# A change to a kernel

A Trainium2 kernel in raw Bass. Each change is traced through the code before it is run; then its result is given, and at the end why.

## The inputs

From the reference program:

~~~python
kernel_name = 'mk_recurrent_d1_jaxref_r8_3ea9d3'
~~~

The reference program's inputs, by name, type and shape:

~~~text
L0_attn_x: float32 [4, 512, 128]
L0_attn_Wq: float32 [8, 128, 128]
L0_attn_Wk: float32 [8, 128, 128]
L0_attn_Wv: float32 [8, 128, 128]
L0_ffn_ln_g: float32 [128]
L0_ffn_ln_b: float32 [128]
L0_ffn_w_qkv: float32 [3072, 128]
L0_ffn_w_lo: float32 [128, 1024]
L0_ffn_rt_q: float32 [2, 128]
L0_ffn_rt_kv: float32 [2, 128]
L0_ffn_qnorm_g: float32 [2, 128]
L0_ffn_cnorm_g: float32 [2, 128]
L0_ffn_null_kv: float32 [2, 2, 16, 1, 64]
L0_ffn_w_q: float32 [2, 1024, 128]
L0_ffn_w_kv: float32 [2, 2048, 128]
L0_ffn_w_out: float32 [2, 128, 1024]
~~~

## The kernel

This version passes the check below. Parts that the changes do not touch are left out, as marked.

~~~python
from contextlib import ExitStack
import numpy as np
import concourse.bass as bass
from concourse import mybir
P = 128
B, N, D = 4, 512, 128
BLK = N // P
NB = B * BLK
HA = 8
DH = 64
H = 16
PAIRS = H // 2
W = 64
NW = N // W
ON_ACT = (3, 4)
WQ = NW - 1
G = 2
NQ, NKV = 32, 128
NITER = 20
CTX = N - W
KV_W0 = 2
KV_ROWS = (WQ - KV_W0) * B * G
Q_ROWS = WQ * B * G
Q_AT = 64
NEG = -1.0e30
TAKEN = -3.0e38
EPS = [max(4.0 * 0.7**i, 0.03) for i in range(NITER + 1)]
LOWEST = -87.33655
SCALE = DH**-0.5
UNITS = 4
F32 = mybir.dt.float32
BF16 = mybir.dt.bfloat16
ALU = mybir.AluOpType
ACT = mybir.ActivationFunctionType
AX = mybir.AxisListType
def kv_row(w, g, b):
    return (w - KV_W0) * G * B + g * B + b
def q_row(w, g, b):
    return w * G * B + g * B + b
def shape_constants():
# ... lines 41 to 48 left out
    c["cos"] = np.tile(cos.T, (P // (DH // 2), 1))
    c["sin"] = np.tile(sin.T, (P // (DH // 2), 1))
    q, odd = np.arange(P)[:, None] % W, np.arange(P)[:, None] // W == 1
# ... lines 52 to 72 left out
    c["eps"] = np.tile(np.stack([1.0 / e, e]).astype(f)[None], (P, 1, 1))
    c["iota"] = np.tile(np.arange(1, P + 1, dtype=f), (P, 1))
# ... lines 75 to 78 left out
CONSTS = ["ident", "causal", "cos", "sin", "window", "rmask", "rinvk", "half", "eps", "iota", "own", "fold"]
def build(nc, dram, out):
    ctx = ExitStack()
    with ctx:
        def sb(name, shape, dt=F32):
            return ctx.enter_context(nc.sbuf_tensor(name, shape, dt))
        def sem(name):
            return ctx.enter_context(nc.semaphore(name))
# ... lines 87 to 115 left out
        NK = sb("NK", [P, G, H])
        NV = sb("NV", [H, G, D])
        gscr = sb("gscr", [P, D])
        RS = sb("RS", [P, CTX])
        RU = sb("RU", [P, CTX])
        RE = sb("RE", [P, CTX])
# ... lines 122 to 134 left out
        EARLY = 14848
        early = sb("early", [P, EARLY])
        STAGE = 13824
        stage = sb("stage", [P, STAGE])
        def part(region, at, shape):
            size = int(np.prod(shape))
            names = "abcdef"[:len(shape)]
            v = region[:, at:at + size]
            if len(shape) == 1:
                return v, at + size
            spec = f"p ({' '.join(names)}) -> p {' '.join(names)}"
            return v.rearrange(spec, **{n: s for n, s in zip(names, shape)}), at + size
        o = 0
        xnT, o = part(early, o, [B, N])
        xlnT, o = part(early, o, [B, N])
        wqk, o = part(early, o, [2, 2, PAIRS // 2, P])
        wv, o = part(early, o, [PAIRS, P])
        bo, o = part(early, o, [PAIRS, D])
        dead_in_b = o
        GA, o = part(early, o, [HA, D])
        wvT, o = part(early, o, [HA, D])
        after_b = o
        wqk_in, o = part(early, o, [PAIRS, 2, 2, 2, DH // 2])
        assert o <= EARLY, o
        o = 0
        xn = sT[:].rearrange("p b (k d) -> p (b k) d", d=D)
# ... lines 161 to 174 left out
        co, o = part(stage, o, [G * PAIRS, D])
        assert o <= STAGE, o
        stats = sb("stats", [P, NB, 6])
        mv = sb("mv", [P, NB, 2])
        var3 = sb("var3", [P, 3, NB])
        rs3 = sb("rs3", [P, 3, NB])
        tmp3 = sb("tmp3", [P, 3, NB])
        o = 0
        yT, o = part(stage, o, [2, N])
        vN, o = part(stage, o, [2, BLK, D])
        simA, o = part(stage, o, [2, 3, N])
        assert o <= before_routed, o
        end_of_a = o
        o = 0
        pB, o = part(stage, o, [2, NW, P])
        pTB, o = part(stage, o, [NW, P])
        vS, o = part(stage, o, [2, BLK, P])
        vB, o = part(stage, o, [2, BLK, P])
        assert o <= before_routed, o
        o = routed_weights
        rc, o = part(stage, o, [2, 2, N])
        rs, o = part(stage, o, [2, 2, N])
        axB, o = part(stage, STAGE - 2 * N, [2, N])
        rot, o = part(early, 0, [2, 2, N])
        qkT, o = part(early, after_b, [2, 2, 2, N])
        assert o <= EARLY, o
        nmB = sb("nmB", [P, 2, NW])
        rsB = sb("rsB", [P, 2, NW])
        riB = sb("riB", [P, NW])
        o = 0
        qsel, o = part(early, o, [G, B, 2 * P])
        pC, o = part(early, o, [3, 4, P])
        U, o = part(early, o, [WQ, H, NQ])
        assert o <= dead_in_b - PAIRS * D, o
        OHQ, o = part(early, dead_in_b, [NB, P])
        assert o <= after_b, o
        axC, o = part(early, after_b, [H, WQ, NQ])
        pTC, o = part(early, o, [2, 4 * P])
        assert o <= EARLY, o
        o = 0
        oT, o = part(stage, o, [B, BLK, G, W])
        OHS, o = part(stage, o, [2, BLK, P])
        oN, o = part(stage, o, [2, BLK, D])
        sN, o = part(stage, o, [2, BLK, D])
        assert o <= routed_weights, o
        o = routed_weights
        XN, o = part(stage, o, [6, D])
# ... lines 222 to 225 left out
        res, o = part(stage, o, [NB, D])
        assert o <= STAGE, o
        nsC = sb("nsC", [P, G, B, WQ + 1, 4])
        nmC = sb("nmC", [P, 3, 4])
# ... lines 230 to 236 left out
        ps = ctx.enter_context(nc.psum_tensor("ps", [P, 8, N], F32))
# ... lines 238 to 278 left out
        sim_out = [sem("sim_a"), sem("sim_b")]
        vB_out = sem("vB_out")
        vB_in = sem("vB_in")
        vS_zero = sem("vS_zero")
        vS_in = sem("vS_in")
# ... lines 284 to 287 left out
        pT_in = sem("pT_in")
        ax_out = sem("ax_out")
# ... lines 290 to 329 left out
        N_CONST = len(CONSTS) - 1 + 7
        def at_least(eng, s, n):
            if not isinstance(n, int) or n > 0:
                eng.wait_ge(s, n)
        def sweep(eng, n, body):
            body(0, True, False)
            with eng.Fori(1, n - 1) as i:
                body(i, False, False)
            body(n - 1, False, True)
        def sequences(eng, body):
            body(0, 0, 0, None)
            for g in range(G):
                if g > 0:
                    body(g, 0, g * B, (g - 1, B - 1, g * B - 1))
                with eng.Fori(1, B) as b:
                    body(g, b, b + g * B, (g, b - 1, b + (g * B - 1)))
        LAST = (G - 1, B - 1, G * B - 1)
        A_STEPS = [[(m, m * P, m * P, (m + 1) * P) for m in range(BLK)],
# ... lines 348 to 350 left out
        J_GA, J_WV, J_XNT, J_XLNT, J_END = 0, 2, 4, 8, 12
        STEP_HEADS = NITER // UNITS
        NU = B * PAIRS
        NG = NU // 2
        PLACED = 2 * 2 * 16
# ... lines 356 to 382 left out
            def place(j, qk, a):
                sp.wait_ge(rot_in, 2 * (2 * j + qk + 1))
                for f in range(2):
                    for h in range(2):
                        at, to = W * a + DH // 2 * h, DH * h + DH // 2 * f
                        sp.dma_start(qkT[to:to + DH // 2, j % 2, qk, a, :],
                                     rot[at:at + DH // 2, qk, f, :]).then_inc(qk_placed[qk][a], 16)
# ... lines 390 to 401 left out
        def _(pool):
# ... lines 403 to 423 left out
            for i, t in enumerate((nkb, nvb)):
                for hf in range(2):
                    rows = slice(hf * DH, (hf + 1) * DH)
                    pool.drain()
                    for g in range(G):
                        flat = t[rows, g].rearrange("p a b -> p (a b)")
                        last = pool.tensor_copy(flat[:, hf::H + 2], nkv[rows, i, g, :])
            last.then_inc(s_null, 1)
            pool.drain()
# ... lines 433 to 435 left out
            def head(h):
                at_least(pool, y_out, 4 * h)
                pool.tensor_copy(gscr[:], GA[:, h, :]).then_inc(g_loaded, 1)
# ... lines 439 to 448 left out
            def add(s):
                k, qk = s % 2, s % 2
                pool.wait_ge(sT_in, 2 if s == 0 else B)
                pool.wait_ge(roped, s + 1)
                if s >= 2:
                    for a in range(2):
                        pool.wait_ge(qk_placed[qk][a], PLACED * (s // 2))
                for f in range(2):
                    to, a, b = rot[:, k, f, :], rc[:, k, f, :], rs[:, k, 1 - f, :]
                    if qk == 1:
                        to = to.rearrange("p (r i t) -> p i r t", r=2, t=W)
                        a, b = (v.rearrange("p (i r t) -> p i r t", r=2, t=W) for v in (a, b))
                    pool.tensor_tensor(to, a, b, (ALU.subtract, ALU.add)[f]).then_inc(rot_in, 1)
            def shifted(u):
                pool.wait_ge(vB_in, u + 1)
                if u >= 2:
                    pool.wait_ge(ax_out, 2 * (u - 1))
                pool.tensor_copy(vS[0:W, u % 2], vB[0:W, u % 2])
                pool.drain()
                pool.tensor_copy(vS[W:P, u % 2, 1:BLK], vB[W:P, u % 2, 0:BLK - 1]).then_inc(vS_in, 1)
                pool.drain()
            def pick_columns(b):
                if b == 0:
                    pool.wait_ge(qcode_in, 1)
                for j in range(BLK):
                    for g in range(G):
                        r = g * B + b
                        t = pool.tensor_scalar(OHQ[:, b * BLK + j, g * W:(g + 1) * W], iota[:, 0:W],
                                               qcode[:, j, r:r + 1], None, ALU.is_equal)
                t.then_inc(ohq_in, 1)
            add(0)
            pool.drain()
            pool.wait_ge(pv_done, B)
            pool.memset(vS[W:P, :, 0, :], 0.0).then_inc(vS_zero, 1)
            pool.drain()
            add(1)
            shifted(0)
            add(2)
            add(3)
            for u in range(NU):
                if u + 1 < NU:
                    shifted(u + 1)
                if u + 4 < NU:
                    add(u + 4)
                if u < B:
                    pick_columns(u)
            pool.wait_ge(qsel_in, B)
            def onehots(g, b, it, k):
                at_least(pool, gx_out, it * 6 + k - 1)
                col = (k + 1 - KV_W0) * G * B + g * B
                pool.tensor_copy(kvcol[:, k % 2, :].unsqueeze(2), kvcode[:, :, bass.ds(b + col, 1)])
                pool.drain()
                for c in range((k + 3) // 2):
                    t = pool.tensor_scalar(OH[:, k % 2, c, :], iota[:], kvcol[:, k % 2, c:c + 1],
                                           None, ALU.is_equal)
                t.then_inc(oh_in, 1)
            def sequence(g, b, it, before):
                onehots(g, b, it, 1)
                onehots(g, b, it, 2)
                for k in range(3, 6):
                    onehots(g, b, it, k)
                    if k == 3 and not before:
                        pool.wait_ge(loc_in, B)
                        pool.memset(oT[:], 0.0).then_inc(oT_zero, 1)
# ... lines 513 to 520 left out
        def _(pe):
            def bank(i, n=1):
                return ps[:, i] if n == 1 else ps[:, i:i + n]
            def job(k):
                at_least(pe, prep_in, k - 3)
                return bank(4 + k % 4)
            def product(to, j, lhs, rhs):
                for k in range(4):
                    h = 8 * (j // 2) + 2 * k + j % 2
                    rows = slice(DH * (h % 2), DH * (h % 2 + 1))
                    t = pe.matmul(to[:, k * D:(k + 1) * D], lhs[rows, h // 2, :], rhs[rows, h // 2, :],
                                  start=True, stop=True)
                return t
# ... lines 534 to 575 left out
            def clear_sums(b):
                pe.matmul(bank(b), identb[:], zerob[:], start=True, stop=False)
            for b in range(B - 1):
                clear_sums(b)
            def a_y(h, b, jobs=0):
                u = 4 * h + b
                pe.wait_ge(g_loaded, h + 1)
                at_least(pe, v_in, u)
                if jobs:
                    pe.wait_ge(w_in, min(jobs, W_W2C + W2C_IN_A))
                pe.matmul(bank(7), gscr[:], xnT[:, b, :], start=True, stop=True).then_inc(y_out, 1)
            def a_v(h, b):
                u = 4 * h + b
                pe.wait_ge(y_in, u + 1)
                for k in range(BLK):
                    t = pe.matmul(ps[:, 7, k * D:(k + 1) * D], xnT[:, b, k * P:(k + 1) * P],
                                  wvT[:, bass.ds(h, 1), :].rearrange("p o d -> p (o d)"), start=True, stop=True)
                t.then_inc(v_out, 1)
            def a_scores(h, b, s):
                u = 4 * h + b
                if s == 0:
                    pe.wait_ge(y_in, u + 1)
                if s == 0:
                    at_least(pe, diag_in, u)
                else:
                    at_least(pe, relu_in, 2 * u + s - 2)
                for m, at, q0, q1 in A_STEPS[s]:
                    t = pe.matmul(ps[:, 4 + s, at:at + q1 - q0], xnT[:, b, m * P:(m + 1) * P],
                                  yT[:, b % 2, q0:q1], start=True, stop=True)
                t.then_inc(sc_out, 1)
            def a_sums(h, b, s):
                u = 4 * h + b
                if s == 0:
                    pe.wait_ge(v_in, u + 1)
                    pe.wait_ge(diag_in, u + 1)
                else:
                    pe.wait_ge(relu_in, 2 * u + s)
                for m, at, q0, q1 in A_STEPS[s]:
                    t = pe.matmul(ps[:, b, q0:q1], vN[:, b % 2, m, :], simA[:, b % 2, s, at:at + q1 - q0],
                                  start=False, stop=False, skip_group_check=True)
                return t
            def weights(job, prior):
                pe.wait_ge(v_in, prior)
                at_least(pe, w_in, job)
                if job == 0:
                    pe.wait_ge(s_wc, 64)
                if job == W_NULL:
                    pe.wait_ge(s_null, 1)
                    for g in range(G):
                        for p in range(PAIRS):
                            pe.matmul(ps[:, 7, g * H:(g + 1) * H], cq[:, g * PAIRS + p, :], nkb[:, g, p, :],
                                      start=(p == 0), stop=(p == PAIRS - 1))
                        for p in range(PAIRS):
                            t = pe.matmul(ps[0:H, 7, P * (g + 1):P * (g + 2)], nvb[:, g, p, :],
                                          co[:, g * PAIRS + p, :], start=(p == 0), stop=(p == PAIRS - 1))
                else:
                    t = product(bank(7), job - W_W2C, cv, co)
                t.then_inc(w_out, 1)
            def score_weights(job, prior):
# ... lines 635 to 638 left out
                for k in range(4):
                    for j, i in ((job, 7), (job + 1, 3)):
                        h = 8 * (j // 2) + 2 * k + j % 2
                        rows = slice(DH * (h % 2), DH * (h % 2 + 1))
                        t = pe.matmul(ps[:, i, k * D:(k + 1) * D], cq[rows, h // 2, :], ck[rows, h // 2, :],
                                      start=True, stop=True)
                        if k == 3:
                            t.then_inc(w_out, 1)
            def close(b):
                pe.matmul(bank(b), identb[:], zerob[:], start=False, stop=True).then_inc(pv_done, 1)
            def b_project(s):
                j, qk = divmod(s, 2)
                b, p = divmod(2 * j, PAIRS)
                if s > 0:
                    pe.wait_ge(roped, s)
                for f in range(2):
                    t = pe.matmul(bank(f), wqk[:, qk, f, p // 2, :], xlnT[:, b, :], start=True, stop=True)
                t.then_inc(qk_out, 1)
            a_y(0, 0)
            a_v(0, 0)
            def head(h, first, last):
                for b in range(UNITS):
                    nh, nb = (h, b + 1) if b < UNITS - 1 else (h + 1, 0)
                    more = not (last and b == UNITS - 1)
                    at = W_W2C + 2 * b
                    jobs = (at, at + 1) if last and 2 * b < W2C_IN_A else ()
                    ready = (0, 4, 6, 8)[b] if first else 0
                    a_scores(h, b, 0)
                    if b > 0:
                        a_sums(h, b - 1, 2)
                    elif not first:
                        a_sums(h - 1, UNITS - 1, 2)
                    if last and b > 0:
                        close(b - 1)
# ... lines 673 to 684 left out
                    if first:
                        if b == 0:
                            score_weights(0, prior=4 * h + b + 2)
                    elif jobs and more:
                        weights(jobs[0], prior=4 * h + b + 2)
                    elif more:
                        a_v(nh, nb)
                    a_scores(h, b, 2)
                    a_sums(h, b, 1)
                    if jobs and more:
                        weights(jobs[1], prior=4 * h + b + 2)
                    if first and b < UNITS - 1:
                        score_weights(2 * b + 2, prior=4 * h + b + 2)
                    if first and b == UNITS - 1:
                        weights(W_NULL, prior=4 * h + b + 2)
            sweep(pe, HA, head)
            b_project(1)
            a_sums(HA - 1, UNITS - 1, 2)
            close(UNITS - 1)
            def code_columns():
                pe.wait_ge(codes, 1)
                for c in range(4):
                    n = min(P, CTX - c * P)
                    pe.transpose(ps[0:n, 4, c * KV_ROWS:(c + 1) * KV_ROWS], RE[0:KV_ROWS, c * P:c * P + n],
                                 ident[0:KV_ROWS, 0:KV_ROWS])
                rows = slice(Q_AT, Q_AT + Q_ROWS)
                pe.transpose(ps[:, 5, 0:Q_ROWS], qhalf[rows, :], ident[rows, rows]).then_inc(code_out, 1)
            def b_values(u):
                b, p = divmod(u, PAIRS)
                if u == 0:
                    pe.wait_ge(sT_in, UNITS - 1)
                if u >= 2:
                    pe.wait_ge(pT_in, 2 * (u - 1))
                for k in range(BLK):
                    t = pe.matmul(ps[:, 2, k * P:(k + 1) * P], xlnT[:, b, k * P:(k + 1) * P],
                                  wv[:, p, :], start=True, stop=True)
                t.then_inc(vB_out, 1)
            def b_scores(u):
                if u > 0:
                    pe.wait_ge(exp_in, 2 * u)
                for h in range(2):
                    pe.matmul(bank(4 + h), identb[:], windowb[:], start=True, stop=True)
                j, a = divmod(u, 2)
                for qk in range(2):
                    pe.wait_ge(qk_placed[qk][a], PLACED * (j + 1))
                qT, flat = qkT[:, j % 2, 0, a, :], qkT[:, j % 2, 1, a, :]
                kT = flat.rearrange("p (r i t) -> p r i t", r=2, t=W)
                for i in range(BLK):
                    for h, odd in ((0, 0), (1, 1), (0, 1), (1, 0)):
                        rows = slice(DH * h, DH * (h + 1))
                        w = 2 * i + odd
                        if odd or i == 0:
                            keys = kT[rows, :, i, :]
                        else:
                            keys = flat[rows, W * i:W * (i + 4)].rearrange("p (c t) -> p c t", t=W)[:, 0:4:3, :]
                        to = ps[W * odd:W * (odd + 1), 4 + h, i * P:(i + 1) * P]
                        t = pe.matmul(to.rearrange("p (c t) -> p c t", t=W), qT[rows, W * w:W * (w + 1)], keys,
                                      start=False, stop=True, skip_group_check=True)
                        if i == BLK - 1:
                            t.then_inc(sim_out[h], 1)
            def b_turn_probs(u):
                pe.wait_ge(vB_in, min(u + 2, NU))
                if u > 0:
                    pe.wait_ge(pT_in, 2 * u)
                for h in range(2):
                    pe.wait_ge(norm_in, 2 * u + h + 1)
                    for i in range(BLK):
                        t = pe.transpose(ps[:, 2 + h, i * P:(i + 1) * P], pB[:, u % 2, BLK * h + i, :], ident[:])
                    t.then_inc(pT_out, 1)
            def b_mix(u):
                pe.wait_ge(pT_in, 2 * (u + 1))
                pe.wait_ge(vS_in, u + 1)
                if u > 0:
                    pe.wait_ge(ax_in, u)
                for i in range(BLK):
                    for odd in range(2):
                        w = 2 * i + odd
                        for h in range(2):
                            rows = slice(DH * h, DH * (h + 1))
                            t = pe.matmul(ps[rows, 6, W * w:W * (w + 1)], (vB if odd else vS)[:, u % 2, i, rows],
                                          pTB[:, BLK * h + i, W * odd:W * (odd + 1)], start=True, stop=True)
                            if w == NW - 1:
                                t.then_inc(ax_out, 1)
            def b_out(u):
                b, p = divmod(u, PAIRS)
                if p == 0 and b > 0:
                    pe.wait_ge(loc_in, b)
                pe.wait_ge(ax_in, u + 1)
                pe.matmul(bank(7), bo[:, p, :], axB[:, u % 2, :], start=(p == 0), stop=(p == PAIRS - 1)).then_inc(out_done, 1)
            def pick_queries(b):
                pe.wait_ge(ohq_in, b + 1)
                if b < 2:
                    pe.wait_ge(roped, NU)
                else:
                    pe.wait_ge(qsel_in, b - 1)
                for j in range(BLK):
                    t = pe.matmul(ps[:, b % 2, j * P:(j + 1) * P], xhat[:, b * BLK + j, :],
                                  OHQ[:, b * BLK + j, :], start=True, stop=True)
                t.then_inc(qsel_out, 1)
            def late_weights(n):
                for j in (n, n + 1):
                    pe.wait_ge(w_in, W_W2C + max(j - 1, W2C_IN_A))
                    product(bank(6 + j % 2), j, cv, co).then_inc(w_out, 1)
            pe.wait_ge(v_in, UNITS * HA)
            b_values(0)
            code_columns()
            late_weights(0)
            late_weights(2)
            b_project(2)
            late_weights(4)
            late_weights(6)
            b_project(3)
            pe.wait_ge(qcode_in, 1)
            pe.wait_ge(w_in, W_W2C + 8)
            pe.wait_ge(vS_zero, 1)
            for u in range(NU):
                b_scores(u)
                if u > 0:
                    b_turn_probs(u - 1)
                if u > 1:
                    b_out(u - 2)
                if u > 0:
                    b_mix(u - 1)
                if u + 1 < NU:
                    b_values(u + 1)
                if u + 4 < NU:
                    b_project(u + 4)
                elif u + 2 >= NU:
                    at = 2 * (u + 2 - NU)
                    pick_queries(at)
                    pick_queries(at + 1)
            end = NU - 1
            pe.wait_ge(exp_in, 2 * NU)
            def gather(b, it, k):
                at_least(pe, xt_in, it * 6 + k)
                if k > 0:
                    at_least(pe, oh_in, it * 5 + k)
                n = 1 if k == 0 else (k + 3) // 2
                for c in range(n):
                    onehot = ident[:] if k == 0 else OH[:, k % 2, c, :]
                    t = pe.matmul(ps[:, 4, 0:D], onehot,
                                  xhat[:, bass.ds(b * BLK + c, 1), :].rearrange("p o d -> p (o d)"),
                                  start=(c == 0), stop=(c == n - 1))
                t.then_inc(gx_out, 1)
            def turn(it, k):
                at_least(pe, xn_in, it * 6 + k + 1)
                pe.transpose(ps[:, 4, P:2 * P], XN[:, k, :], ident[:]).then_inc(xt_out, 1)
            def expand(g, b, it, s):
                if s > 1:
                    at_least(pe, (u_act, u_dve)[s % 2], it * 4 + s // 2)
                elif s == 0:
                    at_least(pe, cout_in, it - 1)
                for i in range(2):
                    t = pe.matmul(ps[:, s % 2, i * WQ * NQ:(i + 1) * WQ * NQ], G2[:, g * H + 2 * s + i, :],
                                  qsel[:, g, bass.ds(b, 1), NQ:].rearrange("p o n -> p (o n)"),
                                  start=True, stop=True)
                t.then_inc(u_out, 1)
            def nulls():
                for g in range(G):
                    for b in range(B):
                        for hf in range(2):
                            n = min(P, (WQ - 4 * hf) * NQ)
                            at = (g * B * 2 + b * 2 + hf) * H
                            t = pe.matmul(ps[0:n, 5, at:at + H], qsel[:, g, b, NQ + hf * P:NQ + hf * P + n], NK[:, g, :],
                                          start=True, stop=True)
                t.then_inc(null_out, 1)
            def scores(it, w):
                k, n = max(w - 1, 0), (W if w == 0 else P)
                pe.wait_ge(xt_in, it * 6 + k + 1)
                if w == 0:
# ... lines 855 to 857 left out
                    at_least(pe, cexp_in, it * WQ)
                elif w >= 3:
                    pe.wait_ge(cexp_in, it * WQ + w - 2)
                for hg in range(4):
# ... lines 862 to 865 left out
            def turn_probs(it, w):
                pe.wait_ge(cnorm_in, it * WQ + w + 1)
                at_least(pe, cpT_in, it * WQ + w)
                for hg in range(4):
                    t = pe.transpose(ps[:, 3, hg * P:(hg + 1) * P], pC[:, w % 3, hg, :], ident[:])
                t.then_inc(cpT_out, 1)
            def mix(it, w):
                n = W if w == 0 else P
                pe.wait_ge(cpT_in, it * WQ + w + 1)
                at_least(pe, cax_in, it * WQ + w)
                pe.matmul(ps[:, 2, :], XN[0:n, max(w - 1, 0), :], pTC[0:n, w % 2, :],
                          start=True, stop=True).then_inc(cax_out, 1)
            def null_probs(it):
                pe.wait_ge(pn16_in, it + 1)
                for w in range(WQ):
                    t = pe.matmul(ps[0:H, 1, 256 + w * NQ:256 + (w + 1) * NQ],
                                  pn16[:, 4 * w:4 * w + 4, :].rearrange("p a b -> p (a b)"), fold[:],
                                  start=True, stop=True)
                t.then_inc(pnT_out, 1)
            def project(g, it, part):
                if part == 0:
                    pe.wait_ge(cax_in, it * WQ + WQ)
                for h in range(part * H // 2, (part + 1) * H // 2):
                    pe.matmul(ps[:, 0, 0:WQ * NQ], W2C[:, g * H + h, :],
                              axC[:, h].rearrange("p w q -> p (w q)"), start=(h == 0), stop=False)
                if part == 1:
                    pe.wait_ge(pnT_in, it + 1)
                    pe.matmul(ps[:, 0, 0:WQ * NQ], NV[:, g, :], pnT[:], start=False, stop=True).then_inc(cout_out, 1)
# ... lines 894 to 950 left out
            sequences(pe, sequence)
            def turn_back(b, early=True, late=True):
                at_least(pe, ft_in, 3 * b)
                if early:
# ... lines 955 to 967 left out
            def spread(b):
                pe.wait_ge(ft_in, 3 * b + 3)
                at_least(pe, y_ready, b)
                for j in range(BLK):
                    to = slice(j * P, (j + 1) * P)
                    pe.matmul(ps[:, 5, to], OHS[:, b % 2, j, :], oN[:, b % 2, j, :], start=True, stop=False)
                    t = pe.matmul(ps[:, 5, to], loc[:, b, to], ident[:], start=False, stop=True)
                t.then_inc(fin_out, 1)
# ... lines 976 to 995 left out
        def _(act):
# ... lines 997 to 1001 left out
            def job(k):
                act.wait_ge(prep_out, k + 1)
                return ps[:, 4 + k % 4, :]
            def evacuate(j0, n, to):
                for j in range(n):
                    act.activation(to[:, 4 * j:4 * j + 4, :], job(j0 + j).rearrange("p (a b) -> p a b", b=D),
                                   ACT.Copy).then_inc(prep_in, 1)
            def by_half(to, j):
                at = 8 * (j // 2) + j % 2
                return to[:, at:at + 7:2, :]
# ... lines 1012 to 1018 left out
            for b in range(B):
                act.activation(xnT[:, b, :], job(J_XNT + b), ACT.Copy).then_inc(prep_in, 1)
            for b in range(B):
                act.activation(xlnT[:, b, :], job(J_XLNT + b), ACT.Identity, bias=lnb[:, 0:1],
                               scale=lng[:, 0:1]).then_inc(prep_in, 1)
            act.activation(cgs[:], cg[:], ACT.Copy, scale=SCALE)
            act.wait_ge(r_start, 1)
            def descend(i, first=False):
                if not first:
                    act.wait_ge(r_u, i)
                act.activation(RE[:], rmask[:] if first else RU[:], ACT.Exp, scale=eps[:, 0, bass.ds(i, 1)],
                               accum_out=rsum[:])
                act.drain()
                act.activation(rln[:], rsum[:], ACT.Ln, scale=rinvk[:, 0:1]).then_inc(r_l, 1)
            def a_y(h, b):
                act.wait_ge(y_out, 4 * h + b + 1)
                act.activation(yT[:, b % 2, :], ps[:, 7, :], ACT.Copy).then_inc(y_in, 1)
            def a_relu(h, b, s):
                act.wait_ge(sc_out, 3 * (4 * h + b) + s + 1)
                n = (N, 2 * P)[s - 1]
                act.activation(simA[:, b % 2, s, 0:n], ps[:, 4 + s, 0:n], ACT.Relu,
                               scale=1.0 / N).then_inc(relu_in, 1)
            def weights(job, at=7):
                act.wait_ge(w_out, job + 1)
                blocks = ps[:, at, :].rearrange("p (a b) -> p a b", b=D)
                if job == W_NULL:
                    for g in range(G):
                        act.activation(NK[:, g, :], ps[:, 7, g * H:(g + 1) * H], ACT.Copy, scale=qg[:, g:g + 1])
                    t = act.activation(NV[:], ps[0:H, 7, P:P * (1 + G)].rearrange("p (g d) -> p g d", g=G), ACT.Copy)
                else:
                    to, gain, j = (G2, qg, job) if job < W_NULL else (W2C, cg, job - W_W2C)
                    g = j * G // 8
                    t = act.activation(by_half(to, j), blocks, ACT.Copy, scale=gain[:, g:g + 1])
                t.then_inc(w_in, 1)
            a_y(0, 0)
            def head(h, first=False, last=False, steps=False, jobs=None):
                for b in range(UNITS):
                    if not (last and b == UNITS - 1):
                        a_y(*((h, b + 1) if b < UNITS - 1 else (h + 1, 0)))
                    busy = jobs is not None and not (last and 2 * b >= W2C_IN_A)
                    a_relu(h, b, 1)
                    if first and b == 0:
                        weights(0)
                        weights(1, 3)
                    elif busy and not first:
                        weights(jobs + 2 * b)
                    a_relu(h, b, 2)
                    if steps:
                        descend(4 * h + b, first=(first and b == 0))
                    if first and b < UNITS - 1:
                        weights(2 * b + 2)
                        weights(2 * b + 3, 3)
                    elif busy and not first:
                        weights(jobs + 2 * b + 1)
                if jobs == 0:
# ... lines 1074 to 1080 left out
            def b_exp(u, h):
                act.wait_ge(max_in, 2 * u + h + 1)
                if h == 0 and u >= 2:
                    act.wait_ge(pT_out, 2 * (u - 1))
                for i in range(BLK):
                    at = BLK * h + i
                    t = act.activation(pB[:, u % 2, at, :], ps[:, 4 + h, i * P:(i + 1) * P], ACT.Exp,
                                       bias=nmB[:, u % 2, at:at + 1], accum_out=rsB[:, u % 2, at:at + 1])
                t.then_inc(exp_in, 1)
            def b_probs(u):
                for h in range(2):
                    act.wait_ge(pT_out, 2 * u + h + 1)
                    act.activation(pTB[:, BLK * h:BLK * (h + 1)], ps[:, 2 + h].rearrange("p (i n) -> p i n", n=P),
                                   ACT.Copy).then_inc(pT_in, 1)
            def b_mixed(u):
                act.wait_ge(ax_out, 2 * (u + 1))
                if u >= 2:
                    act.wait_ge(out_done, u - 1)
                act.activation(axB[:, u % 2, :], ps[:, 6, :], ACT.Copy).then_inc(ax_in, 1)
            def b_valued(u):
                act.wait_ge(vB_out, u + 1)
                act.activation(vB[:, u % 2], ps[:, 2, :].rearrange("p (k d) -> p k d", d=P), ACT.Copy).then_inc(vB_in, 1)
            def b_local(b):
                act.wait_ge(out_done, PAIRS * (b + 1))
                act.activation(loc[:, b, :], ps[:, 7, :], ACT.Copy).then_inc(loc_in, 1)
            act.preload_act_table_set("exp_and_others")
            b_valued(0)
            for j in range(W2C_IN_A, 8):
                weights(W_W2C + j, 6 + j % 2)
            for u in range(NU):
                if u > 0:
                    b_probs(u - 1)
                b_exp(u, 0)
                b_exp(u, 1)
                if u > 0:
                    b_mixed(u - 1)
                if u + 1 < NU:
                    b_valued(u + 1)
                if u > 1 and u % PAIRS == 1:
                    b_local(u // PAIRS - 1)
            end = NU - 1
            def gathered(it, k):
                act.wait_ge(gx_out, it * 6 + k + 1)
                act.activation(XN[:, k, :], ps[:, 4, 0:D], ACT.Copy).then_inc(xn_in, 1)
            def turned(it, k):
                act.wait_ge(xt_out, it * 6 + k + 1)
                act.activation(XT[:, k % 2, :], ps[:, 4, P:2 * P], ACT.Copy).then_inc(xt_in, 1)
            def expanded(g, it, s):
                act.wait_ge(u_out, it * 8 + s + 1)
                act.activation(U[:, :, 2 * s:2 * s + 2, :].rearrange("p w h q -> p h w q"),
                               ps[:, 0, 0:2 * WQ * NQ].rearrange("p (h w q) -> p h w q", h=2, q=NQ),
                               ACT.Copy, scale=cgs[:, g:g + 1]).then_inc(u_act, 1)
            def probs(it, w):
                n, k = (W if w == 0 else P), w % 3
                act.wait_ge(cmax_in, it * WQ + w + 1)
                for hg in range(4):
                    act.activation(pC[:, k, hg, 0:n], ps[:, 5 + k, hg * P:hg * P + n], ACT.Exp,
                                   bias=nmC[:, k, hg:hg + 1], accum_out=rsC[:, k, hg:hg + 1])
                act.activation(pnC[:, 4 * w:4 * w + 4], dnC[:, k, :], ACT.Exp).then_inc(cexp_in, 1)
            def probs_turned(it, w):
                n = W if w == 0 else P
                act.wait_ge(cpT_out, it * WQ + w + 1)
                at_least(act, cax_out, it * WQ + w - 1)
                act.activation(pTC[0:n, w % 2, :], ps[0:n, 3, :], ACT.Copy).then_inc(cpT_in, 1)
            def mixed(it, w):
                act.wait_ge(cax_out, it * WQ + w + 1)
                act.activation(axC[:, :, w, :], ps[:, 2, :].rearrange("p (h q) -> p h q", q=NQ),
                               ACT.Copy).then_inc(cax_in, 1)
            def projected(g, b, it):
                act.wait_ge(cout_out, it + 1)
                act.activation(oT[:, bass.ds(b, 1), 0, g, NQ:].rearrange("p o s -> p (o s)"), ps[:, 0, 0:NQ], ACT.Copy)
                act.activation(oT[:, bass.ds(b, 1), 1:, g, :].rearrange("p o j s -> p (o j) s"),
                               ps[:, 0, NQ:WQ * NQ].rearrange("p (j s) -> p j s", s=W),
                               ACT.Copy).then_inc(cout_in, 1)
            def sequence(g, b, it, before):
                if before:
# ... lines 1157 to 1197 left out
            def turned_back(b, parts=(0, 1, 2)):
                for i in parts:
                    t, k = ((OHS, 4), (sN, 7), (oN, 6))[i]
                    act.wait_ge(ft_out, 3 * b + i + 1)
                    if i == 0:
                        at_least(act, fin_out, b - 1)
                    if i == 1:
                        at_least(act, res_in, b - 1)
                    act.activation(t[:, b % 2], ps[:, k, :].rearrange("p (j n) -> p j n", j=BLK),
                                   ACT.Copy).then_inc(ft_in, 1)
            def exps(b):
                act.wait_ge(y_ready, b + 1)
                at_least(act, res_in, b - 1)
                act.activation(eN[:, b % 2], yN[:, b % 2], ACT.Tanh).then_inc(e_ready, 1)
# ... lines 1212 to 1228 left out
        def _(dve):
            def rsqrt_step(n0, n1):
                r, v, t = rs3[:, n0:n1], var3[:, n0:n1], tmp3[:, n0:n1]
                dve.tensor_tensor(t, r, r, ALU.mult)
                dve.drain()
                dve.tensor_tensor(t, t, v, ALU.mult)
                dve.drain()
                dve.tensor_scalar(t, t, -0.5, 1.5, ALU.mult, ALU.add)
                dve.drain()
                dve.tensor_tensor(r, r, t, ALU.mult)
                dve.drain()
# ... lines 1240 to 1283 left out
            def new_bound(i):
                dve.wait_ge(r_l, i + 1)
                dve.tensor_scalar(rna[:], rln[:], eps[:, 1, bass.ds(i, 1)], rm[:, 0:1], ALU.mult, ALU.add)
                dve.drain()
            def descend(i):
                new_bound(i - 1)
                dve.tensor_tensor(rm[:], rsmax[:], rna[:], ALU.min)
                dve.drain()
                dve.tensor_scalar(RU[:], RS[:], rna[:, 0:1], rm[:, 0:1], ALU.min, ALU.subtract).then_inc(r_u, 1)
            def pick(rows, n):
                dve.max(rm8[rows, :], RU[rows, 0:n])
                dve.drain()
                dve.match_replace(RU[rows, 0:n], rm8[rows, :], RU[rows, 0:n], TAKEN)
                dve.drain()
            def a_v(h, b):
                dve.wait_ge(v_out, 4 * h + b + 1)
                dve.tensor_copy(vN[:, b % 2], ps[:, 7, :].rearrange("p (k d) -> p k d", d=D)).then_inc(v_in, 1)
            def a_diag(h, b):
                dve.wait_ge(sc_out, 3 * (4 * h + b) + 1)
                blocks = lambda t: t.rearrange("p (m n) -> p m n", n=P)
                dve.scalar_tensor_tensor(out=blocks(simA[:, b % 2, 0, :]), in0=blocks(ps[:, 4, :]), scalar=0.0,
                                         in1=causal[:].unsqueeze(1).broadcast_to([P, BLK, P]),
                                         op0=ALU.max, op1=ALU.mult).then_inc(diag_in, 1)
            a_v(0, 0)
            def exponents():
                new_bound(NITER - 1)
                dve.tensor_scalar(RU[:], RS[:], rna[:, 0:1], 0.0, ALU.subtract, ALU.min)
                dve.drain()
                dve.tensor_scalar(RU[:], RU[:], 1.0 / EPS[NITER], LOWEST, ALU.mult, ALU.max)
                dve.drain()
# ... lines 1314 to 1326 left out
            def sums(b):
                dve.wait_ge(pv_done, b + 1)
                dve.tensor_tensor(sT[:, b, :], ps[:, b, :], xnT[:, b, :], ALU.add).then_inc(sT_in, 1)
            PICK_UNITS = (HA - 1 - STEP_HEADS) * UNITS
# ... lines 1331 to 1356 left out
            def b_rope(s):
                k = s % 2
                dve.wait_ge(qk_out, s + 1)
                if s >= 2:
                    dve.wait_ge(rot_in, 2 * (s - 1))
                for to, table in ((rc, cos), (rs, sin)):
                    t = dve.tensor_tensor(to[:, k], ps[:, 0:2], table[:].unsqueeze(1).broadcast_to([P, 2, N]), ALU.mult)
                t.then_inc(roped, 1)
# ... lines 1365 to 1388 left out
            def b_max(u):
                for h in range(2):
                    dve.wait_ge(sim_out[h], 2 * (u + 1))
                    dve.tensor_reduce(nmB[:, u % 2, BLK * h:BLK * (h + 1)], ps[:, 4 + h].rearrange("p (i n) -> p i n", n=P),
                                      AX.X, ALU.max, negate=True).then_inc(max_in, 1)
            def b_norm(u, h):
                at = slice(BLK * h, BLK * (h + 1))
                dve.wait_ge(exp_in, 2 * u + h + 1)
                dve.reciprocal(riB[:, at], rsB[:, u % 2, at])
                dve.drain()
                dve.tensor_tensor(pB[:, u % 2, at], pB[:, u % 2, at],
                                  riB[:, at].unsqueeze(2).broadcast_to([P, BLK, P]), ALU.mult).then_inc(norm_in, 1)
            dve.wait_ge(pv_done, B)
            def picked(b):
                if b == 0:
                    dve.wait_ge(qk_placed[1][1], PLACED * NG)
                dve.wait_ge(qsel_out, b + 1)
                dve.tensor_copy(qsel[:, :, b, :].rearrange("p g (j s) -> p g j s", s=W),
                                ps[:, b % 2, :].rearrange("p (j g s) -> p g j s", g=G, s=W)).then_inc(qsel_in, 1)
# ... lines 1408 to 1419 left out
            def expanded(g, it, s):
                dve.wait_ge(u_out, it * 8 + s + 1)
                dve.tensor_scalar(U[:, :, 2 * s:2 * s + 2, :].rearrange("p w h q -> p h w q"),
                                  ps[:, 1, 0:2 * WQ * NQ].rearrange("p (h w q) -> p h w q", h=2, q=NQ),
                                  cgs[:, g:g + 1], None, ALU.mult).then_inc(u_dve, 1)
            def null_logits():
                dve.wait_ge(null_out, 1)
                for wi in range(4):
                    for h4 in range(4):
                        pick = 1 if wi < WQ - 4 else 2
                        got = ps[NQ * wi:NQ * (wi + 1), 5, 0:2 * P].rearrange("p (m a b) -> p m a b", a=4, b=4)
                        to = nsC[NQ * h4:NQ * (h4 + 1)].rearrange("p g b (f w) a -> p (g b f) w a", f=2)
                        t = dve.tensor_scalar(to[:, 0:2 * G * B:pick, wi, :], got[:, 0:2 * G * B:pick, :, h4], -SCALE,
                                              None, ALU.mult)
                t.then_inc(null_in, 1)
                dve.drain()
            def maxima(g, b, it, w):
                n, k = (W if w == 0 else P), w % 3
                dve.wait_ge(csim_out, it * WQ + w + 1)
                nm = nmC[:, k, :]
                null = nsC[:, g, bass.ds(b, 1), w, :].rearrange("p o a -> p (o a)")
                dve.tensor_reduce(nm, ps[:, 5 + k, :].rearrange("p (h n) -> p h n", n=P)[:, :, 0:n], AX.X,
                                  ALU.max, negate=True)
                dve.drain()
                dve.tensor_tensor(nm, nm, null, ALU.min)
                dve.drain()
                dve.tensor_tensor(dnC[:, k, :], nm, null, ALU.subtract).then_inc(cmax_in, 1)
            def norms(it, w):
                n, k = (W if w == 0 else P), w % 3
                dve.wait_ge(cexp_in, it * WQ + w + 1)
                at = slice(4 * w, 4 * w + 4)
                dve.tensor_tensor(riC[:, at], rsC[:, k, :], pnC[:, at], ALU.add)
                dve.drain()
                dve.reciprocal(riC[:, at], riC[:, at])
                dve.drain()
                dve.tensor_tensor(pC[:, k, :, 0:n], pC[:, k, :, 0:n],
                                  riC[:, at].unsqueeze(2).broadcast_to([P, 4, n]), ALU.mult).then_inc(cnorm_in, 1)
            def probs_turned(it, w):
                n = W if w == 0 else P
                dve.wait_ge(cpT_out, it * WQ + w + 1)
                at_least(dve, cax_out, it * WQ + w - 1)
                dve.tensor_copy(pTC[0:n, w % 2, :], ps[0:n, 3, :]).then_inc(cpT_in, 1)
            def spread_null(it):
                dve.drain()
                dve.tensor_tensor(pnall[:], pnC[:], riC[:], ALU.mult)
                dve.drain()
                at_least(dve, pnT_out, it)
                dve.tensor_tensor(pn16[:], pnall[:].unsqueeze(2).broadcast_to([P, WQ * 4, 4]),
                                  own[:, 0:4].unsqueeze(1).broadcast_to([P, WQ * 4, 4]),
                                  ALU.mult).then_inc(pn16_in, 1)
            def null_turned(it):
                dve.wait_ge(pnT_out, it + 1)
                dve.tensor_copy(pnT[:], ps[0:H, 1, 256:256 + WQ * NQ]).then_inc(pnT_in, 1)
# ... lines 1473 to 1505 left out
            def mean(b):
                dve.wait_ge(fin_out, b + 1)
                at_least(dve, sy_ready, b - 1)
                dve.tensor_tensor(yN[:, b % 2], ps[:, 5, :].rearrange("p (j n) -> p j n", j=BLK),
                                  rcnt[:, :, b:b + 1].broadcast_to([P, BLK, D]), ALU.mult).then_inc(y_ready, 1)
# ... lines 1511 to 1524 left out
def kernel(L0_attn_x, L0_attn_Wq, L0_attn_Wk, L0_attn_Wv, L0_ffn_ln_g, L0_ffn_ln_b, L0_ffn_w_qkv, L0_ffn_w_lo,
# ... lines 1526 to 1532 left out
    rows = lambda w: w.reshape(PAIRS, P, D).transpose(1, 0, 2)
# ... lines 1534 to 1550 left out
    dram = {k[3:]: nc.dram_tensor(k, v.shape, mybir.dt.from_np(v.dtype), kind="ExternalInput").ap()
            for k, v in arrays.items()}
    out = nc.dram_tensor("out", (B, N, D), F32, kind="ExternalOutput").ap()
# ... lines 1554 to 1557 left out
~~~

## The check

Each version is built for the chip and then run in the instruction-level simulator with its race detector on. The run must end, and the outputs must be finite and agree with the reference within bounds. A version can fail by a data race, a semaphore race, a deadlock, NaN or inf, wrong values, a read of memory that it has not written, or a refusal by the build. The simulator fills memory that was never written with NaN and refuses most reads of bytes that still belong to an earlier tile.

## Change 1, to the kernel above

~~~diff
--- before.py
+++ after.py
@@ -189,11 +189,14 @@
         pB, o = part(stage, o, [2, NW, P])
         pTB, o = part(stage, o, [NW, P])
         vS, o = part(stage, o, [2, BLK, P])
-        vB, o = part(stage, o, [2, BLK, P])
         assert o <= before_routed, o
         o = routed_weights
         rc, o = part(stage, o, [2, 2, N])
         rs, o = part(stage, o, [2, 2, N])
+        vB1, o = part(stage, o, [BLK, UNITS, P])
+        assert o <= STAGE - 2 * N, o
+        vB0, _ = part(early, dead_in_b, [BLK, UNITS, P])
+        vB = (vB0, vB1)
         axB, o = part(stage, STAGE - 2 * N, [2, N])
         rot, o = part(early, 0, [2, 2, N])
         qkT, o = part(early, after_b, [2, 2, 2, N])
@@ -460,16 +463,19 @@
                         a, b = (v.rearrange("p (i r t) -> p i r t", r=2, t=W) for v in (a, b))
                     pool.tensor_tensor(to, a, b, (ALU.subtract, ALU.add)[f]).then_inc(rot_in, 1)
             def shifted(u):
-                pool.wait_ge(vB_in, u + 1)
+                four, p = divmod(u, UNITS)
+                pool.wait_ge(vB_in, UNITS * (four + 1))
                 if u >= 2:
                     pool.wait_ge(ax_out, 2 * (u - 1))
-                pool.tensor_copy(vS[0:W, u % 2], vB[0:W, u % 2])
+                v = vB[four % 2][:, :, p, :]
+                pool.tensor_copy(vS[0:W, u % 2], v[0:W])
                 pool.drain()
-                pool.tensor_copy(vS[W:P, u % 2, 1:BLK], vB[W:P, u % 2, 0:BLK - 1]).then_inc(vS_in, 1)
+                pool.tensor_copy(vS[W:P, u % 2, 1:BLK], v[W:P, 0:BLK - 1]).then_inc(vS_in, 1)
                 pool.drain()
             def pick_columns(b):
                 if b == 0:
                     pool.wait_ge(qcode_in, 1)
+                    pool.wait_ge(ax_out, 2 * (NU - UNITS))
                 for j in range(BLK):
                     for g in range(G):
                         r = g * B + b
@@ -490,8 +496,9 @@
                     shifted(u + 1)
                 if u + 4 < NU:
                     add(u + 4)
-                if u < B:
-                    pick_columns(u)
+                if 0 <= u - (NU - UNITS) < B // 2:
+                    pick_columns(2 * (u - (NU - UNITS)))
+                    pick_columns(2 * (u - (NU - UNITS)) + 1)
             pool.wait_ge(qsel_in, B)
             def onehots(g, b, it, k):
                 at_least(pool, gx_out, it * 6 + k - 1)
@@ -709,16 +716,17 @@
                                  ident[0:KV_ROWS, 0:KV_ROWS])
                 rows = slice(Q_AT, Q_AT + Q_ROWS)
                 pe.transpose(ps[:, 5, 0:Q_ROWS], qhalf[rows, :], ident[rows, rows]).then_inc(code_out, 1)
-            def b_values(u):
-                b, p = divmod(u, PAIRS)
-                if u == 0:
+            def b_values(c):
+                four, k = divmod(c, BLK)
+                b, half4 = divmod(four, PAIRS // UNITS)
+                if c == 0:
                     pe.wait_ge(sT_in, UNITS - 1)
-                if u >= 2:
-                    pe.wait_ge(pT_in, 2 * (u - 1))
-                for k in range(BLK):
-                    t = pe.matmul(ps[:, 2, k * P:(k + 1) * P], xlnT[:, b, k * P:(k + 1) * P],
-                                  wv[:, p, :], start=True, stop=True)
-                t.then_inc(vB_out, 1)
+                elif c < UNITS:
+                    pe.wait_ge(vB_in, c)
+                else:
+                    pe.wait_ge(pT_in, 2 * (c - UNITS))
+                pe.matmul(bank(2), xlnT[:, b, k * P:(k + 1) * P], wv[:, UNITS * half4:UNITS * (half4 + 1), :],
+                          start=True, stop=True).then_inc(vB_out, 1)
             def b_scores(u):
                 if u > 0:
                     pe.wait_ge(exp_in, 2 * u)
@@ -743,7 +751,7 @@
                         if i == BLK - 1:
                             t.then_inc(sim_out[h], 1)
             def b_turn_probs(u):
-                pe.wait_ge(vB_in, min(u + 2, NU))
+                pe.wait_ge(vB_in, min(u + UNITS + 1, NU))
                 if u > 0:
                     pe.wait_ge(pT_in, 2 * u)
                 for h in range(2):
@@ -761,7 +769,9 @@
                         w = 2 * i + odd
                         for h in range(2):
                             rows = slice(DH * h, DH * (h + 1))
-                            t = pe.matmul(ps[rows, 6, W * w:W * (w + 1)], (vB if odd else vS)[:, u % 2, i, rows],
+                            four, p = divmod(u, UNITS)
+                            v = vB[four % 2][:, i, p, rows] if odd else vS[:, u % 2, i, rows]
+                            t = pe.matmul(ps[rows, 6, W * w:W * (w + 1)], v,
                                           pTB[:, BLK * h + i, W * odd:W * (odd + 1)], start=True, stop=True)
                             if w == NW - 1:
                                 t.then_inc(ax_out, 1)
@@ -789,11 +799,14 @@
             b_values(0)
             code_columns()
             late_weights(0)
+            b_values(1)
             late_weights(2)
             b_project(2)
+            b_values(2)
             late_weights(4)
             late_weights(6)
             b_project(3)
+            b_values(3)
             pe.wait_ge(qcode_in, 1)
             pe.wait_ge(w_in, W_W2C + 8)
             pe.wait_ge(vS_zero, 1)
@@ -805,8 +818,8 @@
                     b_out(u - 2)
                 if u > 0:
                     b_mix(u - 1)
-                if u + 1 < NU:
-                    b_values(u + 1)
+                if u + UNITS < NU:
+                    b_values(u + UNITS)
                 if u + 4 < NU:
                     b_project(u + 4)
                 elif u + 2 >= NU:
@@ -1097,9 +1110,11 @@
                 if u >= 2:
                     act.wait_ge(out_done, u - 1)
                 act.activation(axB[:, u % 2, :], ps[:, 6, :], ACT.Copy).then_inc(ax_in, 1)
-            def b_valued(u):
-                act.wait_ge(vB_out, u + 1)
-                act.activation(vB[:, u % 2], ps[:, 2, :].rearrange("p (k d) -> p k d", d=P), ACT.Copy).then_inc(vB_in, 1)
+            def b_valued(c):
+                four, k = divmod(c, BLK)
+                act.wait_ge(vB_out, c + 1)
+                act.activation(vB[four % 2][:, k], ps[:, 2, :].rearrange("p (r d) -> p r d", d=P),
+                               ACT.Copy).then_inc(vB_in, 1)
             def b_local(b):
                 act.wait_ge(out_done, PAIRS * (b + 1))
                 act.activation(loc[:, b, :], ps[:, 7, :], ACT.Copy).then_inc(loc_in, 1)
@@ -1107,6 +1122,8 @@
             b_valued(0)
             for j in range(W2C_IN_A, 8):
                 weights(W_W2C + j, 6 + j % 2)
+                if j in (1, 3, 7):
+                    b_valued({1: 1, 3: 2, 7: 3}[j])
             for u in range(NU):
                 if u > 0:
                     b_probs(u - 1)
@@ -1114,8 +1131,8 @@
                 b_exp(u, 1)
                 if u > 0:
                     b_mixed(u - 1)
-                if u + 1 < NU:
-                    b_valued(u + 1)
+                if u + UNITS < NU:
+                    b_valued(u + UNITS)
                 if u > 1 and u % PAIRS == 1:
                     b_local(u // PAIRS - 1)
             end = NU - 1
~~~

### Trace

Step 1. The hunks, in order.
- Layout: the stage buffer `vB` goes. `vB1` sits after `rc` and `rs` in stage, `vB0` at `dead_in_b` in early, each [BLK, UNITS, P].
- Pool `shifted`: waits for whole fours on `vB_in` and reads `vB[four % 2][:, :, p, :]`.
- Pool `pick_columns`: gains a wait on `ax_out`. Its calls move to u = 28 and 29, two each.
- PE `b_values(c)`: one matmul of 512 columns into bank 2 per token block, with new waits on `vB_in` and `pT_in`.
- PE `b_turn_probs`: waits `vB_in` up to u + 5. `b_mix` reads the new `vB`.
- PE prologue: `b_values(1)`, `(2)`, `(3)` among the late weights. The loop issues `b_values(u + UNITS)`.
- ACT `b_valued(c)`: same chunking. The prologue runs chunks 1, 2, 3 after weights j = 1, 3, 7, and the loop runs u + 4.

Step 2. Layout. In floats, early holds `xnT` 0–2048, `xlnT` to 4096, `wqk` to 6144, `wv` to 7168, `bo` to 8192. So `dead_in_b` = 8192, and `GA` and `wvT` run to 10240 = `after_b`. `vB0` needs 4·4·128 = 2048 floats, 8192–10240, exactly the space of `GA` and `wvT`, and stops where `qkT` starts. `vB1` occupies `routed_weights` + 4096 to + 6144. The lines that set `routed_weights` are left out, so no total can be formed; the assert guards the limit under `axB`. Its overlap with the routed weights matters only through `cv`, whose last reader is `late_weights(6)`. The first `vB1` write is `b_valued(4)`, behind `b_values(4)`, which is behind those matmuls on PE. The skill's TensorE page says matmuls complete in program order, so `vB_out` = 5 implies those reads ended.

Step 3. Is `GA`/`wvT` dead when chunk 0 lands? PE runs `pe.wait_ge(v_in, UNITS * HA)` before `b_values(0)`, so all 32 `a_v` products have been evacuated, ending `wvT`. Each `a_y` waited `g_loaded` to 8, ending the printed `GA` reads. ACT writes after `vB_out`, which follows both.

Step 4. `vB` reuse. Four f overwrites four f − 2, whose last unit is 4f − 5. Chunk c = 4f is issued at u = 4f − 4, after `b_mix(u - 1)` = `b_mix(4f - 5)`. For f = 2, c = 8 is issued at u = 4 after `b_mix(3)`. For f = 7, c = 28 at u = 24 after `b_mix(23)`. Pool's reads of that four are covered because `b_mix` waits `vS_in`. Reuse is ordered.

Step 5. `OHQ` shares 8192–10240 with `vB0`. Four 6 (units 24–27) is the last in `vB0`; four 7 uses `vB1`. `pe` meets `ax_out` = 56 after `b_mix(27)`, and `pool.wait_ge(ax_out, 2 * (NU - UNITS))` is 56. PE needs `ohq_in` 1 and 2 at u = 30, 3 and 4 at u = 31. Pool writes them at u = 28 and 29, with `shifted(30)` waiting only `ax_out` 58 from `b_mix(28)`, issued by PE at u = 29. No cycle.

Step 6. Prologue progress. `late_weights(0)` starting at j = 0 points to W2C_IN_A = 0, though its definition is left out.
- `b_values(1)` waits `vB_in` 1: ACT's `b_valued(0)` needs only `vB_out` 1.
- `b_values(2)` waits 2: ACT passes weights 0 and 1, both issued by then, and runs `b_valued(1)`.
- `late_weights(4)` needs weights through j = 3; on ACT `b_valued(2)` follows, whose matmul is already issued.
- `b_values(3)` waits `vB_in` 3: `b_valued(2)` follows weight 3. `b_valued(3)` then follows weight 7.
- Pool stalls in `shifted(0)` on `vB_in` 4, but `b_project(3)` needs `roped` 3, for which `b_rope(2)` needs only `rot_in` 2 from `add(0)`.

No circular wait appears. Totals: chunks 0–3 and 4–31 give 32, which the last `shifted` needs.

Step 7. Bank 2 between chunks. The matmul for chunk c overwrites bank 2 with `start=True`, so ACT's read of chunk c − 1 must have completed. For c = 1, 2, 3 the line is `pe.wait_ge(vB_in, c)`, which is right. For c = 4 the branch is `pe.wait_ge(pT_in, 2 * (c - UNITS))`, that is `pT_in` ≥ 0, which holds nothing back. What else orders `b_valued(3)` before `b_values(4)`?

Step 8. PE's path after `b_values(3)`:
- `pe.wait_ge(qcode_in, 1)`: query codes; its producer is partly left out, but no printed line ties it to bank 2.
- `pe.wait_ge(w_in, W_W2C + 8)`: met by the completion of ACT's `weights(W_W2C + 7, 7)`. On ACT, `b_valued(3)` comes after that one, since the line is `b_valued({1: 1, 3: 2, 7: 3}[j])` behind `weights`. The count proves nothing about `b_valued(3)`.
- `pe.wait_ge(vS_zero, 1)`: Pool's memset, issued before `shifted(0)`.
- `b_scores(0)`: u = 0 skips `exp_in`. It waits `qk_placed[0][0]` and `qk_placed[1][0]` ≥ 64, from `place(0, 0, 0)` and `place(0, 1, 0)`, which wait `rot_in` 2 and 4. Those come from `add(0)` and `add(1)`, both ahead of `shifted(0)` on Pool, so they do not carry `vB_in` 4.
- At u = 0 `b_turn_probs`, `b_out` and `b_mix` are all skipped; `b_values(4)` follows at once.

Before the change the same `w_in` wait did cover this point: `b_valued(0)` stood ahead of all the weights on ACT. Moving chunk 3 behind weight 7 lost that cover.

Step 9. So PE may write bank 2, partitions 0–127, while ACT's Copy of chunk 3 reads it, and nothing printed orders them. The skill's PSUM page says a TensorE write and a ScalarE read on the same bank and quadrant at once raise a collision, with no arbitration. `b_scores(0)` takes time, but elapsed time is no ordering.

Step 10. Later chunks. At u = 1, `b_turn_probs(0)` waits `vB_in` ≥ 5 before it writes bank 2, and `b_values(5)` then waits `pT_in` 2, so both the chunk 4 read and the probability read have finished. At u = 16, `b_turn_probs(15)` waits 20 and c = 20 waits `pT_in` 32. At u = 27, c = 31 waits `pT_in` 54, and chunk 30 is covered by `vB_in` 31. Only c = 4 is open.

Step 11. Values and legality. `b_values` uses `xlnT` block k of sequence b as stationary, and pairs 4·half4 to + 3 of `wv` as 512 contiguous moving columns into one 2 KiB bank, within the limit. `vB[f][:, k, p]` is then token block k of pair p, as `shifted` and `b_mix` index it. The output is two-dimensional where the moving operand is three-dimensional; the element counts agree, and the Trainium skill does not say that shapes must match further.

Step 12. Weighing. Layout, reuse, progress and indices hold. The one fault found is bank 2 at the first trip: `b_values(4)` against `b_valued(3)`, unordered on every schedule of the printed waits. The forecast is a data race on PSUM bank 2; a builder objection to the matmul's shapes is a small remaining possibility.

Verdict before the run: it fails with a data race (chance of passing: 12 in 100).

### Result

The version failed with a data race.

~~~text
PsumBankConflict: PSUM bank conflict (core 0): PE WRITE(ps) and the earlier Activation READ(ps) both use PSUM bank 2, partitions 0-31, and nothing orders them: the earlier instruction is Activation instruction #176 and engine PE is only synchronized with Activation instructions through #175.
Prior Instruction I-5167 : ACT Activation wait:S[vB_out]>=4 out=[dt.float32@early_set+9728:[[14848, 128], [1, 512]]] in=[dt.float32@ps_set+1024:[[4096, 128], [1, 512]], 0, 1, 0] func=ActivationFunctionType.Copy  update:S[vB_in]++1
Current Instruction I-1887 :  PE Matmult wait:S[pT_in]>=0 out=[dt.float32@ps_set+1024:[[4096, 128], [1, 512]]] in=[dt.float32@early_set+6656:[[14848, 128], [1, 512]], dt.float32@early_set+2048:[[14848, 128], [1, 128]]] start_tensor_calc=True stop_tensor_calc=True tile_size=(128, 128) tile_position=(0, 0)  update:S[vB_out]++1
~~~

## Trying a fix

Steps 7 to 9 found this. Activation #176, I-5167 with `vB_out` ≥ 4, is `b_valued(3)`; I-1887 with `pT_in` ≥ 0 is `b_values(4)`. PE is synchronized only through #175, so chunk 4 itself must wait for `vB_in` 4.

~~~diff
--- before.py
+++ after.py
@@ -722,5 +722,5 @@
                 if c == 0:
                     pe.wait_ge(sT_in, UNITS - 1)
-                elif c < UNITS:
+                elif c <= UNITS:
                     pe.wait_ge(vB_in, c)
                 else:
~~~

`b_values(4)` now waits `vB_in` ≥ 4, which `b_valued(3)` raises before ACT's loop, with its matmul already issued, so no circle forms. The next increment follows `vB_out` 5, after the wait. Chunks from 5 on are covered by `b_turn_probs`. The remaining risk is `vB1` sharing stage space with tiles of the last phase, whose layout is partly left out. Chance of passing: 84 in 100.

The patched version passed the check.

The patched version passed in the simulator; it was not run on a chip. The patch cures the fault and keeps the whole change: PE only loses the start of chunk 4 before chunk 3 is read. "must wait" is too strong: running `b_valued(3)` ahead of weight 7 would likely let the `w_in` wait cover it. The pass also settles the stage-space risk, which rested on left-out lines, for this check.

## Why change 1 failed

The message's rule is that a TensorE write and a ScalarE read of one bank and quadrant need ordering. Before the change, `b_valued(0)` stood ahead of all those `weights` jobs on ACT, so PE's `w_in` wait covered the read. A chip on which the two overlap raises PSUM_COLLISION, and the read may return wrong data. Whether they overlap in time was not tried on a chip.

The trace in hindsight. The forecast was right. Steps 7 and 8 decided it: the wait for 0, then the finding that the `w_in` count "proves nothing about `b_valued(3)`".

Step 5 says "`shifted(30)` waiting only `ax_out` 58", but it also waits `vB_in` 32, which `b_valued(31)` raises in ACT's turn at u = 27, so the conclusion stands.

Step 6 inferred `W2C_IN_A` = 0 from `late_weights(0)`. Step 2 relied on left-out lines for `routed_weights` and for what shares the bytes of `vB1`. Step 8 set `qcode_in` aside although the line that raises it is not printed; the message confirms that it does not cover the read. The patched version, which differs from the failing one in the `c <= UNITS` line alone, settles the doubts left in steps 2, 6 and 11 for the simulator: space, progress and the matmul's operand shapes. Step 10's recount, that only c = 4 is open, also holds.

To carry over. When the evacuation of a PSUM bank is split or moved, check each reuse of the bank, the first trip after the prologue included: a wait whose count comes to 0 orders nothing, and an older wait covers the bank's last read only if that read is still ordered before the awaited increment, by its place on the same engine or through other waits.
